# A change to a kernel

A Trainium2 kernel in raw Bass. Each change is traced through the code before it is run; then its result is given, and at the end why.

## The inputs

The reference program's inputs, by name, type and shape:

~~~text
x: float32 [6250, 256]
src: int32 [100000]
dst: int32 [100000]
edge_type_16: int32 [100000]
L0_gnn_relvectors: float32 [16, 256]
L0_gnn_w_ih: float32 [768, 256]
L0_gnn_w_hh: float32 [768, 256]
L0_gnn_b_ih: float32 [768]
L0_gnn_b_hh: float32 [768]
L0_ffn_sW1: float32 [256, 256]
L0_ffn_sb1: float32 [256]
L0_ffn_sW2: float32 [256, 128]
L0_ffn_sb2: float32 [128]
L0_ffn_sW3: float32 [128, 256]
L0_ffn_sb3: float32 [256]
L0_ffn_eW1: float32 [4, 256, 128]
L0_ffn_eb1: float32 [4, 128]
L0_ffn_eW2: float32 [4, 128, 64]
L0_ffn_eb2: float32 [4, 64]
L0_ffn_eW3: float32 [4, 64, 256]
L0_ffn_eb3: float32 [4, 256]
L0_ffn_gW: float32 [256, 4]
L0_ffn_gb: float32 [4]
L1_gnn_W: float32 [256, 256]
L1_gnn_b: float32 [256]
L1_ffn_Wr: float32 [256, 8]
L1_ffn_br: float32 [8]
L1_ffn_ln_g: float32 [8, 256]
L1_ffn_ln_b: float32 [8, 256]
L1_ffn_W1: float32 [8, 256, 1024]
L1_ffn_b1: float32 [8, 1024]
L1_ffn_W2: float32 [8, 1024, 256]
L1_ffn_b2: float32 [8, 256]
~~~

## The kernel

This version passes the check below. Parts that the changes do not touch are left out, as marked.

~~~python
from contextlib import ExitStack
import concourse.bass as bass
from concourse import mybir
F32 = mybir.dt.float32
F16 = mybir.dt.float16
FR = mybir.dt.float32r
I32 = mybir.dt.int32
ALU = mybir.AluOpType
ACT = mybir.ActivationFunctionType
AX = mybir.AxisListType.X
ds = bass.ds
P = 128
N = 6250
D = 256
# ... lines 15 to 17 left out
NT = (N + P - 1) // P
NPAD = NT * P
GW = 4
GROUPS = NT // GW
SIZES = [1] + [GW] * (GROUPS - 1) + [GW // 2] * 2
LAST = len(SIZES) - 1
W = GW * P
EP, EJ = 112, 7
# ... lines 26 to 29 left out
LANDED = 4
BLOCKS = CHUNKS // U
PASS = -(-(BLOCKS + M) // M) * M
# ... lines 33 to 38 left out
BIG = float(1 << 20)
EPS = 1e-5
H = 1024
HC = H // P
# ... lines 43 to 45 left out
TT = 256
SUB = TT // P
CAP = NPAD + TT
ECOLS = CAP // P
LCOLS = E1 * ECOLS + SUB
# ... lines 51 to 53 left out
CREDIT = 1
LOOP = "the loop's bounds and the edge windows keep it inside"
def program(nc, a, out):
    assert NT == GROUPS * GW + 1 and EP * EJ * P >= NE and BLOCKS % LANDED == 0 and BLOCKS % 2 == 0 and M == MH and PASS % M == 0
    def narrow(value, low, high):
        return nc.s_assert_within(value, low, high, skip_runtime_bounds_check_because=LOOP)
    with ExitStack() as ctx:
        def sem(name):
            return ctx.enter_context(nc.semaphore(name))
        def sb(name, shape, dt, where=None):
            return (where or ctx).enter_context(nc.sbuf_tensor(name, shape, dt))
        bank = [ctx.enter_context(nc.psum_tensor(f"bank{i}", [P, 512], F32)) for i in range(8)]
        free_after = nc.dram_tensor("free_after", (NT, PASS), I32).ap()
# ... lines 67 to 73 stand in the diff
        ones = sb("ones", [P, P], F32)
        eps = sb("eps", [P, 1], F32)
        eps_scaled = sb("eps_scaled", [P, 1], F32)
        unscale = sb("unscale", [P, P], F32)
        zeros = sb("zeros", [P, D], F32)
        inv_deg = sb("inv_deg", [P, NT], F32)
        place = sb("place", [P, NT * 2], I32)
        to_list = sb("to_list", [P, LCOLS], I32)
        from_list = sb("from_list", [P, LCOLS], I32)
        lists = sb("lists", [1, 3 * E1 + 1], I32)
        ts_idx = sb("ts_idx", [P, GW, E1], F32)
        def x_cols(first, count):
            return x_res[:, ds(first * D, count * D)]
# ... lines 87 to 89 left out
        srcT = sb("srcT", [P, CHUNKS], I32, graph)
        windows = sb("windows", [1, 3 * NT], I32, graph)
        passes = sb("passes", [1, 1], I32, graph)
        frees = sb("frees", [1, PASS], I32, graph)
        early = sb("early", [1, NT], I32, graph)
        tbase = sb("tbase", [P, NT], F32, graph)
        iota_row = sb("iota_row", [P, P], F16, graph)
        zlhs = zeros[:, 0:P // 2].bitcast(F16)
        zrhs = zeros[:, 0:2 * D // 2].bitcast(F16)
# ... lines 99 to 105 left out
        def settled(eng):
            eng.sem_inc(waits_passed, 1)
        def halves(w):
            return [(half, 2 * half, min(2, w - 2 * half)) for half in range((w + 1) // 2)]
        class Chain:
            def __init__(self, eng, name, per):
                self.eng, self.sem, self.per = eng, sem(name), per
            def begin(self, round_):
                base = round_ * self.per
                self.base, self.n = base if isinstance(base, int) else self.eng.snap(base), 0
            def link(self, instruction):
                self.n += 1
                instruction.then_inc(self.sem, 1)
                self.eng.wait_ge(self.sem, self.base + self.n)
            def end(self):
                assert self.n <= self.per, self.n
                if self.n < self.per:
                    self.eng.sem_inc(self.sem, self.per - self.n)
# ... lines 124 to 134 left out
        def ln_variance(dve, chain, var_ready, w, w0, stats_, mean_var_):
            settled(dve)
            for i in range(w):
                last = nc.vector.bn_stats(stats_[:, i, :], x_cols(w0 + i, 1))
            chain.link(last)
            settled(dve)
# ... lines 141 to 146 left out
        def ln_apply(w0, w, out_=None, mean_var_=None, rstd_=None):
            out_, mean_var_, rstd_ = out_ or h4, mean_var_ or mean_var, rstd_ or rstd
            for i in range(w):
                last = nc.vector.tensor_scalar(out_[:, i, :], x_cols(w0 + i, 1), mean_var_[:, i, 0:1],
# ... lines 151 to 259 left out
        with nc.Block() as block:
            @block.sync
            def _(sp):
                sp.wait_ge(edges_clear, 1)
# ... lines 264 to 275 left out
                sp.dma_start(x_res[0:N - (NT - 1) * P, (NT - 1) * D:NT * D],
                             a["x"][(NT - 1) * P:N, :]).then_inc(x_tail_loaded, 16)
                sp.sem_inc(s_left, CREDIT + 1)
                sp.wait_ge(lohi_ready, 2)
                sp.dma_start(free_after[:, :], free_i[0:NT, :]).then_inc(free_stored, 16)
                def store(g, w, buffers):
                    part_ = buffers[5]
                    sp.wait_ge(s_lo, TURN_CREDIT + 2 * g + (2 if w > 1 else 1))
                    sp.dma_start(table1[ds(g * W, w * P), :].rearrange("(t p) d -> p t d", p=P),
                                 part_[:, 0:w, :]).then_inc(s_out, 16)
                    sp.wait_ge(s_out, 16 * g + 16)
                    sp.sem_inc(s_left, 1)
                table1_groups(sp, lambda g, w, buffers: [lambda: store(g, w, buffers)])
                sp.wait_ge(free_stored, 16)
            @block.gpsimd
            def _(pool):
                nc.gpsimd.iota(iw[0][:, :], pattern=[[1, P]], base=0, channel_multiplier=0).then_inc(iotas, 1)
                nc.gpsimd.iota(iw[1][:, :], pattern=[[-P, NT]], base=(NT - 1) * P, channel_multiplier=0).then_inc(iotas, 1)
                nc.gpsimd.iota(iw[2][:, :], pattern=[[-P, NT], [0, EJ]], base=(NT - 1) * P, channel_multiplier=0).then_inc(iotas, 1)
                nc.gpsimd.iota(iw[3][:, :], pattern=[[-1, EJ]], base=CHUNKS - 1, channel_multiplier=-EJ).then_inc(iotas, 1)
                nc.gpsimd.iota(iw[4][:, :], pattern=[[0, GW], [1, E1]], base=0, channel_multiplier=0).then_inc(iotas, 1)
                nc.gpsimd.iota(upto_i[:, :], pattern=[[1, PASS]], base=0, channel_multiplier=0).then_inc(iotas, 1)
                nc.gpsimd.iota(base_i[:, :], pattern=[[1, PASS]], base=MH - M + 1, channel_multiplier=PASS).then_inc(iotas, 1)
# ... lines 299 to 302 left out
                nc.gpsimd.memset(zeros[:, :], 0.0).then_inc(consts_ready, 1)
# ... lines 304 to 310 left out
                nc.gpsimd.affine_select(out=mirror[:, :], in_=mirror[:, :], compare_op=ALU.not_equal, fill=1.0,
                                        base=1 - EP, pattern=[[1, EP]], channel_multiplier=1).then_inc(consts_ready, 1)
                nc.gpsimd.affine_select(out=unscale[:, :], in_=unscale[:, :], compare_op=ALU.not_equal, fill=1.0 / SCALE,
                                        base=0, pattern=[[-1, P]], channel_multiplier=1)
                nc.gpsimd.affine_select(out=ident[:, :], in_=ident[:, :], compare_op=ALU.not_equal, fill=1.0,
                                        base=0, pattern=[[-1, P]], channel_multiplier=1).then_inc(consts_ready, 1)
                nc.gpsimd.affine_select(out=ustrict[:, :], in_=ones[:, :], compare_op=ALU.is_gt, fill=0.0,
                                        base=0, pattern=[[1, P]], channel_multiplier=-1).then_inc(consts_ready, 1)
            @block.scalar
            def _(act):
                n = 0
                def load(dst, src):
                    nonlocal n
                    n += 1
                    act.dma_start(dst, src, allow_slow_non_contiguous=True).then_inc(loads_done, 16)
# ... lines 326 to 355 left out
                def stages(g, w, buffers):
                    _, mean_var_, stdev_, _, h4_, part_ = buffers
                    def high():
                        for half, lo, k in halves(w):
                            act.wait_ge(s_h, g + 1)
                            act.wait_ge(s_left, g + CREDIT)
# ... lines 362 to 365 left out
                act.sem_inc(s_lo, TURN_CREDIT)
                act.sem_inc(s_hi, TURN_CREDIT)
# ... lines 368 to 382 left out
            def _(dve):
# ... lines 384 to 439 left out
                first, last, seen, bump, nth, top, spare_a, spare_b = (tables[:, k, :] for k in range(8))
# ... lines 441 to 613 left out
        def pool_chunks(pool, q, run):
            count = pool.value_load(passes[0:1, 0:1], min_val=1, max_val=NT)
            with pool.Fori(0, count) as p:
# ... lines 617 to 619 left out
                def ready(i, blocks):
                    pool.wait_ge(q.landed[i % LANDED],
                                 p * (BLOCKS // LANDED * 16 * U) + (i // LANDED + 1) * (16 * U))
                    pool.sem_inc(q.rows_ready, blocks)
# ... lines 624 to 627 left out
                for i in range(BLOCKS):
                    for s in range(U):
# ... lines 630 to 632 left out
                        nc.gpsimd.indirect_dma_start(
                            out=rows[:, k % (M * U), 0:ROW], out_offset=None, in_=q.table,
                            in_offset=bass.IndirectOffsetOnAxis(srcT[:, k:k + 1], axis=0)).then_inc(q.landed[i % LANDED], 16)
# ... lines 636 to 646 left out
        def dve_onehots_of(dve, q, t, j0, j1):
            before = dve.snap(window_first(dve, t) + t)
            first = narrow(dve.value_load(windows[0:1, ds(t + 2 * NT, 1)]), 0, PASS)
            base = tbase[:, ds(t, 1)]
# ... lines 651 to 669 left out
        def pe_window(pe, q, t, acc):
            first = window_first(pe, t)
# ... lines 672 to 749 left out
        S = {n: sem("d_" + n) for n in names}
# ... lines 751 to 854 left out
        def pe_d4(pe, g, w):
            n = w * P
            pe.wait_ge(S["gates_ready"], g + 1)
# ... lines 858 to 960 left out
        def act_d5(act, g, w):
# ... lines 962 to 966 left out
            act.wait_ge(S["lo_done"], CREDIT + 2 * g + 2)
# ... lines 968 to 1009 left out
        def dve_d2(dve, chain, g, w):
# ... lines 1011 to 1016 left out
            if not (isinstance(g, int) and g == 0):
                dve.wait_ge(S["hi_done"], CREDIT + 2 * g)
            ln_apply(first_tile(g), w).then_inc(S["h1_ready"], 1)
        def dve_d3(dve, chain, g, w):
# ... lines 1021 to 1042 left out
            dve.sem_inc(S["gates_ready"], 1)
# ... lines 1044 to 1067 left out
        def dve_d5(dve, chain, g, w):
            for half, lo, k in halves(w):
                dve.wait_ge(S["hi_done"], CREDIT + 2 * g + half + 1)
# ... lines 1071 to 1075 left out
        def act_empty(act, g, i):
# ... lines 1077 to 1081 left out
            nc.scalar.activation(red4[:, slot, :], summed(t)[:, 0:D], ACT.Copy).then_inc(S["high_out"], 1)
# ... lines 1083 to 1089 left out
        def dve_empty(dve, g, i):
            t = first_window(g) + i
            dve.wait_ge(q1.done, t + 1)
            dve.wait_ge(S["high_out"], t + 1)
# ... lines 1094 to 1097 left out
        def run_graph(gather, steps, eng):
# ... lines 1099 to 1107 left out
            for g in range(3, LAST - 1):
# ... lines 1109 to 1113 left out
            for g in (LAST - 1, LAST):
                for i in range(GW):
                    steps[i](g - 1, size(g - 1))
                    if i in ((0, 2) if g < LAST else (0, 3)):
# ... lines 1118 to 1120 left out
            for i in range(GW):
                steps[i](LAST, size(LAST))
                if i == 0:
                    steps[GW](LAST - 1, size(LAST - 1))
            steps[GW](LAST, size(LAST))
# ... lines 1126 to 1137 left out
        with nc.Block() as block:
# ... lines 1139 to 1142 left out
            def _(pe):
                pe.sem_inc(q1.used, MH)
# ... lines 1145 to 1147 left out
            def _(act):
                act.sem_inc(S["hi_done"], CREDIT)
                act.sem_inc(S["lo_done"], CREDIT)
                act.dma_start(spare[:, 0:1], zeros[:, 0:1], allow_slow_non_contiguous=True).then_inc(S["table2_out"], 16)
                run_graph(lambda g, i: act_emptied1(act, g, i),
                          [lambda g, w, f=f: f(act, g, w) for f in (act_d1, act_d2, act_d3, act_d4, act_d5)], act)
                act.wait_ge(S["table2_out"], 16 * (LAST + 2))
# ... lines 1155 to 1163 left out
        ffn = ctx.enter_context(ExitStack())
        W1 = sb("W1", [P, C, H], F32, ffn)
        W2 = sb("W2", [P, HC, D], F32, ffn)
        W1_high, W1_low = ([sb(f"W1_{n}0", [P, C, H], FR, ffn)] for n in ("high", "low"))
        W2_high, W2_low = ([sb(f"W2_{n}0", [P, HC, D], FR, ffn)] for n in ("high", "low"))
        b2 = [sb(f"b2_{b}", [P, D], F32, ffn) for b in range(2)]
# ... lines 1170 to 1176 stand in the diff
            raw = ((W1[:, :, :], a["L1_ffn_W1"][ds(e, 1), :, :].rearrange("a (c p) h -> p (a c) h", p=P)),
                   (W2[:, :, :], a["L1_ffn_W2"][ds(e, 1), :, :].rearrange("a (c p) h -> p (a c) h", p=P)))
            small = ((b1[b][:, :], a["L1_ffn_b1"][ds(e, 1), :].rearrange("a (c p) -> p (a c)", p=P)),
                     (b2[b][:, :], a["L1_ffn_b2"][ds(e, 1), :].to_broadcast([P, D])),
                     (lng[b][:, 0:C], a["L1_ffn_ln_g"][ds(e, 1), :].rearrange("a (c p) -> p (a c)", p=P)),
# ... lines 1182 to 1186 left out
        def load_raw(eng, e):
            for dst, src in expert_loads(0, e)[0]:
                eng.dma_start(dst, src, allow_slow_non_contiguous=True).then_inc(X[first_expert(e) + "raw_loaded"], 16)
        def load_small(eng, b, e):
            for dst, src in expert_loads(b, e)[1]:
                eng.dma_start(dst, src, allow_slow_non_contiguous=True).then_inc(X[first_expert(e) + "small_loaded"], 16)
# ... lines 1193 to 1208 left out
        layer1 = ctx.enter_context(ExitStack())
        rows, onehot, spare, stats, mean_var, stdev, rstd = layer_buffers(1, layer1)
        f1 = router_buffers("f1", layer1, E1)
        xnT = sb("xnT", [P, C, W], F32, layer1)
        sums4 = sb("sums4", [P, GW, D], F32, layer1)
        sumsT = sb("sumsT", [P, C, W], F32, layer1)
        gcn_b = sb("gcn_b", [P, D], F32, layer1)
        filled = sb("filled", [P, NT], F32, layer1)
        chosen = sb("chosen", [P, GW, E1], F32, layer1)
        rank = sb("rank", [P, GW, E1], F32, layer1)
        total = sb("total", [P, GW, E1], F32, layer1)
        region = sb("region", [P, E1], F32, layer1)
        count = sb("count", [P, E1], F32, layer1)
        pos_f = sb("pos_f", [P, GW, 2], F32, layer1)
        pos = sb("pos", [P, 2 * GW], I32, layer1)
        high = sb("high", [P, 2 * GW], I32, layer1)
        high_f = sb("high_f", [P, 2 * GW], F32, layer1)
        low_f = sb("low_f", [P, 2 * GW], F32, layer1)
# ... lines 1227 to 1238 stand in the diff
            for c in range(C):
                for i in range(w):
                    last = nc.tensor.transpose(bank[c][:, i * P:(i + 1) * P], sums4[:, i, c * P:(c + 1) * P],
                                               ident[:, :])
# ... lines 1243 to 1266 left out
        def pe_e2(pe, g, w):
            flat = chosen[:, 0:w, :].rearrange("p t e -> p (t e)")
            pe.wait_ge(R["chosen_ready"], g + 1)
            nc.tensor.matmul(bank[2][:, W // 4:W // 4 + w * E1], ustrict[:, :], flat, start=True, stop=True)
            nc.tensor.matmul(bank[2][:, W // 2:W // 2 + w * E1], ones[:, :], flat, start=True, stop=True).then_inc(R["rank_ps"], 1)
        def pe_e3(pe, g, w):
            first, last_ = isinstance(g, int) and g == 0, isinstance(g, int) and g == LAST
            for k in range(2 * w):
                pe.wait_ge(R["lists_hot"], first_window(g) * 2 + k + 1)
                nc.tensor.matmul(bank[3][:, 0:LCOLS - SUB], lowhot[:, k, :], highhot[:, k, :],
                                 start=first and k == 0, stop=last_ and k == 2 * w - 1,
                                 skip_group_check=True).then_inc(R["listed"], 1)
# ... lines 1279 to 1292 left out
        def act_e3(act, g, w):
            act.wait_ge(R["xn_ready"], g + 1)
            act.wait_ge(R["gates_ready"], g + 1)
            act.dma_start(normal[ds(first_tile(g) * P, w * P), :].rearrange("(t p) d -> p t d", p=P),
                          xn[:, 0:w, :]).then_inc(R["xn_out"], 16)
        def dve_e1(dve, chain, g, w):
# ... lines 1299 to 1305 left out
            for i in range(w):
                t = first_tile(g) + i
                last = nc.vector.scalar_tensor_tensor(x_cols(t, 1), gcn_b[:, :], filled[:, ds(t, 1)], x_cols(t, 1),
                                                      ALU.mult, ALU.add)
            chain.link(last)
            for half, lo, k in halves(w):
                dve.wait_ge(R["gcn_ps"], 2 * g + half + 1)
                for i in range(lo, lo + k):
                    t = first_tile(g) + i
                    last = nc.vector.scalar_tensor_tensor(
                        x_cols(t, 1), bank[half][:, (i - lo) * D:(i - lo + 1) * D], inv_deg[:, ds(t, 1)], x_cols(t, 1),
# ... lines 1317 to 1319 left out
            if not (isinstance(g, int) and g == 0):
                dve.wait_ge(R["xn_out"], 16 * g)
                dve.wait_ge(R["xnT_ps"], g)
            ln_apply(first_tile(g), w, xn[:, :, 0:D]).then_inc(R["xn_ready"], 1)
        def dve_e2(dve, chain, g, w):
# ... lines 1325 to 1336 left out
            nc.vector.tensor_tensor(gate1, eq[0], m1.unsqueeze(2).to_broadcast([P, w, E1]), ALU.mult)
            chain.link(nc.vector.tensor_tensor(gate2, eq[1], m2.unsqueeze(2).to_broadcast([P, w, E1]), ALU.mult))
            nc.vector.tensor_tensor(xn[:, 0:w, D:NROW], gate1, gate2, ALU.add).then_inc(R["gates_ready"], 1)
        def dve_e3(dve, chain, g, w):
            eq = [f1[k][:, 0:w, :] for k in ("eq1", "eq2")]
            dve.wait_ge(R["rank_ps"], g + 1)
            nc.vector.tensor_copy(rank[:, 0:w, :], bank[2][:, W // 4:W // 4 + w * E1].rearrange("p (t e) -> p t e", e=E1))
            chain.link(nc.vector.tensor_copy(total[:, 0:w, :], bank[2][:, W // 2:W // 2 + w * E1].rearrange("p (t e) -> p t e", e=E1)))
# ... lines 1345 to 1355 left out
            chain.link(nc.vector.scalar_tensor_tensor(low_f[:, 0:2 * w], high_f[:, 0:2 * w], -float(P), flat,
                                                      ALU.mult, ALU.add))
            if isinstance(g, int) and g == 0:
                dve.wait_ge(R["cols_ready"], 2)
            else:
                dve.wait_ge(R["listed"], first_window(g) * 2)
            for k in range(2 * w):
                nc.vector.tensor_scalar(lowhot[:, k, :], iota_row[:, :], low_f[:, k:k + 1], None, ALU.is_equal)
                nc.vector.tensor_scalar(highhot[:, k, :], iota_cols[:, 0:LCOLS - SUB], high_f[:, k:k + 1],
                                        place_f[:, ds(first_tile(g) * 2 + k, 1)], ALU.is_equal,
                                        ALU.mult).then_inc(R["lists_hot"], 1)
            chain.end()
        def evacuate2(dve, g, i):
# ... lines 1369 to 1371 left out
            dve.wait_ge(R["high_out"], t + 1)
            nc.vector.tensor_tensor(sums4[:, slot_of(g, i), :], sums4[:, slot_of(g, i), :], acc[:, D:ROW],
                                    ALU.add).then_inc(q2.evacuated, 1)
        def act_high_out(act, g, i):
            t = first_window(g) + i
            acc = BANKS2[i] if not (isinstance(t, int) and t == 0) else BANKS2[GW - 1]
            act.wait_ge(q2.done, t + 1)
            if not (isinstance(g, int) and g == 0):
                act.wait_ge(R["sumsT_ps"], g)
            nc.scalar.activation(sums4[:, slot_of(g, i), :], acc[:, 0:D], ACT.Copy).then_inc(R["high_out"], 1)
# ... lines 1382 to 1401 stand in the diff
                pe.sem_inc(q2.used, MH)
                steps = [lambda g, w: pe_e0(pe, g, w), lambda g, w: pe_e1(pe, g, w), lambda g, w: pe_e2(pe, g, w), lambda g, w: pe_e3(pe, g, w), nothing]
                run_graph(lambda g, i: pe_windows(pe, q2, g, i, BANKS2), steps, pe)
            @block.scalar
            def _(act):
                act.dma_start(gcn_b[:, :], a["L1_gnn_b"].rearrange("(j p) -> j p", j=1).to_broadcast([P, D]),
                              allow_slow_non_contiguous=True).then_inc(R["gcn_b_loaded"], 16)
# ... lines 1409 to 1413 left out
                act.wait_ge(R["xn_out"], 16 * (LAST + 1))
            @block.vector
            def _(dve):
                start = Chain(dve, "count_chain", 32)
                start.begin(0)
                nc.vector.tensor_scalar(filled[:, :], inv_deg[:, :], -1.0, 1.0, ALU.mult,
                                        ALU.add).then_inc(R["filled_ready"], 1)
# ... lines 1421 to 1430 stand in the diff
                rows_i, tiles_i = lists[0:1, 0:E1], lists[0:1, E1:2 * E1]
                start.link(nc.vector.tensor_tensor(rows_i, count[0:1, :], region[0:1, :], ALU.subtract))
                start.link(nc.vector.tensor_scalar(tiles_i, rows_i, float(TT - 1), float(TILES_MIN * TT), ALU.add, ALU.max))
                start.link(nc.vector.tensor_single_scalar(tiles_i, tiles_i, TT.bit_length() - 1, ALU.arith_shift_right))
                start.link(nc.vector.memset(lists[0:1, 2 * E1:2 * E1 + 1], 0))
                for e in range(E1):
                    start.link(nc.vector.tensor_tensor(lists[0:1, 2 * E1 + e + 1:2 * E1 + e + 2],
                                                       lists[0:1, 2 * E1 + e:2 * E1 + e + 1],
# ... lines 1439 to 1458 stand in the diff
        hid_high, hid_low = (sb(f"hid_{n}", [P, HC, TT], FR, ffn) for n in ("high", "low"))
        b2_of_tile = sb("b2_of_tile", [P, SUB, D], F32, ffn)
# ... lines 1461 to 1473 stand in the diff
                    e = pair * 2 + b
                    if before_expert:
                        before_expert(b, e, pair)
                    tiles = eng.value_load(lists[0:1, ds(e + E1, 1)], min_val=TILES_MIN, max_val=NPAD // TT + 1)
                    first = eng.value_load(lists[0:1, ds(e + 2 * E1, 1)], min_val=0, max_val=E1 * (NPAD // TT + 1))
                    for j, step in enumerate(beside):
                        body(b, e, j, eng.snap(first + j), lambda: step(b, e, pair))
                    with eng.Fori(len(beside), tiles) as j:
                        body(b, e, j, eng.snap(first + j), lambda: None)
                    if after_expert:
                        after_expert(b, e, pair)
        def all_tiles(eng):
            return eng.value_load(lists[0:1, 3 * E1:3 * E1 + 1], min_val=TILES_MIN * E1, max_val=E1 * (NPAD // TT + 1))
        def weights_ready(eng):
            return lambda b, e, pair: eng.wait_ge(X["weights_ready"], e * 2 + 2)
        def expert_ready(eng):
            def ready(b, e, pair):
                eng.wait_ge(X["weights_ready"], e * 2 + 2)
                eng.wait_ge(X["first_small_loaded"], 16 * SMALL)
                eng.wait_ge(X["small_loaded"], e * (16 * SMALL) + CREDIT)
# ... lines 1494 to 1500 left out
        with nc.Block() as block:
            @block.sync
            def _(sp):
                sp.sem_inc(X["small_loaded"], CREDIT)
                load_raw(sp, 1)
                with sp.Fori(0, E1 // 2) as pair:
                    for b in range(2):
                        e = pair * 2 + b
                        sp.wait_ge(X["expert_done"], e + CREDIT)
                        settled(sp)
                        def next_small():
                            sp.wait_ge(X["weights_ready"], e * 2 + 4)
                            settled(sp)
                            load_small(sp, 1 - b, narrow(e + 1, 1, E1 - 1))
# ... lines 1515 to 1522 stand in the diff
                def shift_to(n, at):
                    shift.begin(n)
                    pool.wait_ge(X["y_ready"], n * SUB + 1)
                    settled(pool)
                    for newer, older in ((to_mid[:, :], to_old), (to_new[:, :], to_mid), (to_list[:, at], to_new)):
                        shift.link(nc.gpsimd.tensor_copy(older[:, :], newer))
                        settled(pool)
# ... lines 1530 to 1538 stand in the diff
                            out=xs[:, s, :], out_offset=None, in_=normal,
                            in_offset=bass.IndirectOffsetOnAxis(rows_of[:, s:s + 1], axis=0)).then_inc(X["xs_loaded"], 16)
                def store(n):
                    for s in range(SUB):
# ... lines 1543 to 1567 stand in the diff
                def turn_tile(n):
                    pe.wait_ge(X["xs_loaded"], n * (16 * SUB) + 16 * SUB)
                    for c in range(C):
                        for s in range(SUB):
                            o = c * TT + s * P
# ... lines 1573 to 1581 left out
                def tile(b, e, j, n, step):
                    pe.wait_ge(X["xe_ready"], n + 1)
                    for hc in range(HC):
                        if hc % 2 == 0:
                            pe.wait_ge(X["gelu_done"], n * HC + hc + 2)
                        o = (hc % 2) * TT
                        for c in range(C):
                            block_ = slice(hc * P, (hc + 1) * P)
                            last = halves_product(bank[1 + hc // 2][:, o:o + TT],
                                                  (W1_high[b][:, c, block_], W1_low[b][:, c, block_]),
                                                  (xe_high[:, c, :], xe_low[:, c, :]), c == 0, c == C - 1)
                        if hc % 2 == 1:
                            last.then_inc(X["g1_ps"], 1)
                    turn_tile(n + 1)
                    pe.wait_ge(X["y_ready"], n * SUB + 2 * SUB)
                    for hc in range(HC):
                        if hc % 2 == 0:
                            pe.wait_ge(X["hid_ready"], n * PAIRS + hc // 2 + 1)
                        for s in range(SUB):
                            tokens = slice(s * P, (s + 1) * P)
                            last = halves_product(bank[5 + s][:, 0:D], (hid_high[:, hc, tokens], hid_low[:, hc, tokens]),
                                                  (W2_high[b][:, hc, :], W2_low[b][:, hc, :]), hc == 0, hc == HC - 1)
                    last.then_inc(X["y_ps"], 1)
                def expert_end(b, e, pair):
                    nc.tensor.matmul(bank[7][:, 0:P], zeros[:, 0:P], zeros[:, 0:P], start=True,
                                     stop=True).then_inc(X["expert_done"], 1)
                for s in range(SUB):
                    last = nc.tensor.matmul(bank[5 + s][:, 0:D], zeros[:, 0:P], zeros[:, 0:D], start=True, stop=True)
                last.then_inc(X["y_ps"], 1)
                pe.sem_inc(X["xs_turned"], CREDIT)
                pe.sem_inc(X["expert_done"], CREDIT)
# ... lines 1613 to 1615 left out
            def _(act):
                act.sem_inc(X["gelu_done"], HC)
                def tile(b, e, j, n, step):
                    for pair in range(PAIRS):
                        act.wait_ge(X["g1_ps"], n * PAIRS + pair + 1)
                        for hc in (2 * pair, 2 * pair + 1):
                            o = (hc % 2) * TT
                            nc.scalar.activation(hid[:, hc, :], bank[1 + pair][:, o:o + TT], ACT.Gelu,
                                                 bias=b1[b][:, hc:hc + 1]).then_inc(X["gelu_done"], 1)
                        act.wait_ge(X["gelu_done"], n * HC + HC + 2 * pair + 2)
                        both = slice(2 * pair, 2 * pair + 2)
                        nc.scalar.activation(hid_high[:, both, :], hid[:, both, :], ACT.Copy).then_inc(X["hid_high"], 1)
# ... lines 1628 to 1634 stand in the diff
                    dve.wait_ge(X["y_ps"], n + 1)
                    dve.wait_ge(X["y_out"], n * (16 * SUB) + 16 * SUB)
                    dve.wait_ge(X["b2_known"], n * KNOWN + KNOWN)
                    for s in range(SUB):
                        nc.vector.scalar_tensor_tensor(ys[:, s, :], bank[5 + s][:, 0:D], share_of_tile[:, s:s + 1],
                                                       b2_of_tile[:, s, :], ALU.mult, ALU.add).then_inc(X["y_ready"], 1)
                def tile(b, e, j, n, step):
                    dve.wait_ge(X["xs_turned"], CREDIT + n + 1)
                    dve.wait_ge(X["b2_known"], n * KNOWN + KNOWN)
                    settled(dve)
                    nc.vector.tensor_copy(share[:, :], xs[:, :, ds(e + D, 1)].rearrange("p s a -> p (s a)")).then_inc(X["share_taken"], 1)
                    for c in range(C):
                        last = nc.vector.tensor_scalar(xe[:, c, :], bank[0][:, c * TT:(c + 1) * TT], lng[b][:, c:c + 1],
                                                       lng[b][:, C + c:C + c + 1], ALU.mult, ALU.add)
                    last.then_inc(X["xe_high"], 1)
                    dve.wait_ge(X["xe_high"], 2 * n + 1)
                    nc.vector.tensor_copy(xe_high[:, :, :], xe[:, :, :]).then_inc(X["xe_high"], 1)
                    dve.wait_ge(X["xe_high"], 2 * n + 2)
                    nc.vector.tensor_tensor(xe_low[:, :, :], xe[:, :, :], xe_high[:, :, :].bitcast(F32),
# ... lines 1654 to 1671 stand in the diff
                nc.vector.memset(b2_of_tile[:, :, :], 0.0).then_inc(X["b2_known"], KNOWN - 1)
                nc.vector.memset(share_of_tile[:, :], 0.0).then_inc(X["b2_known"], 1)
                def second_rest(rest):
                    return lambda b, e, pair: unless_last(dve, b, pair, lambda: rest(dve, 1 - b, e + 1))
                expert_tiles(dve, tile, expert_ready(dve),
# ... lines 1677 to 1679 left out
        ffn.close()
# ... lines 1681 to 1685 left out
def kernel(**inputs):
# ... lines 1687 to 1692 left out
    for name in _INS:
        v = _np.ascontiguousarray(inputs[name])
        arrays[f"in_{name}_dram"] = v
        args[name] = nc.dram_tensor(f"in_{name}_dram", v.shape, _mybir.dt.from_np(v.dtype), kind="ExternalInput").ap()
    out = nc.dram_tensor("out_0_dram", (N, D), _mybir.dt.float32, kind="ExternalOutput").ap()
# ... lines 1698 to 1700 left out
~~~

## The check

Each version is built for the chip and then run in the instruction-level simulator with its race detector on. The run must end, and the outputs must be finite and agree with the reference within bounds. A version can fail by a data race, a semaphore race, a deadlock, NaN or inf, wrong values, a read of memory that it has not written, or a refusal by the build. The simulator fills memory that was never written with NaN and refuses most reads of bytes that still belong to an earlier tile.

## Change 1, to the kernel above

~~~diff
--- before.py
+++ after.py
@@ -67,7 +67,6 @@
         table1 = nc.dram_tensor("table1", (NPAD, PARTS * D), F16).ap()
         table2 = nc.dram_tensor("table2", (NPAD, PARTS * D), F16).ap()
         normal = nc.dram_tensor("normal", (NPAD, NROW), F32).ap()
-        totals = nc.dram_tensor("totals", (NPAD + TT, D), F32).ap()
         x_res = sb("x_res", [P, NT * D], F32)
         ident = sb("ident", [P, P], F32)
         ustrict = sb("ustrict", [P, P], F32)
@@ -1170,7 +1169,7 @@
         b1 = [sb(f"b1_{b}", [P, HC], F32, ffn) for b in range(2)]
         lng = [sb(f"lng_{b}", [P, 2 * C], F32, ffn) for b in range(2)]
         names = ("raw_loaded small_loaded first_raw_loaded first_small_loaded high_ready weights_ready b2_known xs_loaded xs_turned share_taken rows_known xe_high "
-                 "xe_ready g1_ps gelu_done hid_high hid_ready y_ps y_ready y_out expert_done totals_begun all_out copied_out").split()
+                 "xe_ready g1_ps gelu_done hid_high hid_ready y_ps y_ready y_out expert_done out_begun base_loaded base_used rows_begun").split()
         X = {n: sem("x_" + n) for n in names}
         SMALL = 4
         def expert_loads(b, e):
@@ -1227,12 +1226,12 @@
         place_f = sb("place_f", [P, NT * 2], F32, layer1)
         xn = sb("xn", [P, GW, NROW], F32, layer1)
         iota_cols = sb("iota_cols", [P, LCOLS], F32, layer1)
-        spare_to = sb("spare_to", [P, LCOLS], F32, layer1)
+        past_end = sb("past_end", [P, LCOLS], F32, layer1)
         lowhot = sb("lowhot", [P, 2 * GW, P], F32, layer1)
         highhot = sb("highhot", [P, 2 * GW, LCOLS - SUB], F32, layer1)
         q2 = Gather("g2", table2, False)
         names = ("gcn_b_loaded filled_ready sumsT_ps sumsT_sb gcn_ps var std xn_ready xnT_ps xnT_sb logit_ps lg_ready ex_ready chosen_ready rank_ps "
-                 "cols_ready spares_ready xn_out lists_hot listed high_out gates_ready").split()
+                 "cols_ready xn_out lists_hot listed high_out gates_ready").split()
         R = {n: sem("r_" + n) for n in names}
         def pe_e0(pe, g, w):
             pe.wait_ge(q2.evacuated, first_window(g) + w)
@@ -1382,20 +1381,19 @@
         with nc.Block() as block:
             @block.sync
             def _(sp):
-                sp.dma_start(totals[NPAD:NPAD + TT, :].rearrange("(s p) d -> p s d", p=P),
-                             zeros[:, :].unsqueeze(1).to_broadcast([P, SUB, D])).then_inc(X["totals_begun"], 16)
                 sp.wait_ge(q2.done, NT)
                 for g in range(LAST + 1):
                     t, w = first_tile(g), size(g)
                     sp.wait_ge(R["xn_ready"], g + 1)
-                    sp.dma_start(totals[t * P:(t + w) * P, :].rearrange("(t p) d -> p t d", p=P),
-                                 x_cols(t, w).rearrange("p (t d) -> p t d", d=D)).then_inc(X["totals_begun"], 16)
+                    if t + w < NT:
+                        sp.dma_start(out[t * P:(t + w) * P, :].rearrange("(t p) d -> p t d", p=P),
+                                     x_cols(t, w).rearrange("p (t d) -> p t d", d=D)).then_inc(X["out_begun"], 16)
+                    else:
+                        sp.dma_start(out[t * P:N, :], x_cols(t, w)[0:N - t * P, :]).then_inc(X["out_begun"], 16)
             @block.gpsimd
             def _(pool):
                 nc.gpsimd.iota(from_list[:, :], pattern=[[1, LCOLS]], base=0,
                                channel_multiplier=0).then_inc(R["cols_ready"], 1)
-                nc.gpsimd.iota(to_list[:, :], pattern=[[0, LCOLS // SUB], [1, SUB]], base=NPAD,
-                               channel_multiplier=SUB).then_inc(R["spares_ready"], 1)
                 pool_chunks(pool, q2, 3)
             @block.tensor
             def _(pe):
@@ -1421,10 +1419,9 @@
                 start.link(nc.vector.tensor_scalar(region[:, :], ts_idx[:, 0, :], float(CAP), None, ALU.mult))
                 start.link(nc.vector.tensor_copy(count[:, :], region[:, :]))
                 dve.wait_ge(R["cols_ready"], 1)
-                dve.wait_ge(R["spares_ready"], 1)
                 nc.vector.tensor_copy(iota_cols[:, :], from_list[:, :])
-                nc.vector.tensor_copy(place_f[:, :], place[:, :]).then_inc(R["cols_ready"], 1)
-                start.link(nc.vector.tensor_copy(spare_to[:, :], to_list[:, :]))
+                start.link(nc.vector.tensor_copy(place_f[:, :], place[:, :]))
+                dve.sem_inc(R["cols_ready"], 1)
                 chain = Chain(dve, "layer1_chain", 64)
                 run_graph(dve_gather(dve, q2, evacuate2),
                           [lambda g, w, f=f: f(dve, chain, g, w) for f in (dve_e1, dve_e2, dve_e3)] + [nothing, nothing], dve)
@@ -1439,20 +1436,21 @@
                                                        lists[0:1, E1 + e:E1 + e + 1], ALU.add))
                 listed = bank[3][:, 0:LCOLS - SUB]
                 all_, empty = slice(0, LCOLS - SUB), slice(LCOLS - SUB, LCOLS)
-                nc.vector.tensor_copy(to_list[:, empty], spare_to[:, empty])
+                nc.vector.memset(to_list[:, empty], NPAD)
                 nc.vector.memset(from_list[:, empty], 0)
                 dve.wait_ge(R["listed"], 2 * NT)
-                nc.vector.scalar_tensor_tensor(spare_to[:, all_], listed, 0.0, spare_to[:, all_], ALU.is_equal, ALU.mult)
+                nc.vector.tensor_scalar(past_end[:, all_], listed, 0.0, float(NPAD), ALU.is_equal, ALU.mult)
                 start.link(nc.vector.tensor_scalar(from_list[:, all_], listed, 1.0, 0.0, ALU.subtract, ALU.max))
-                nc.vector.tensor_tensor(to_list[:, all_], from_list[:, all_], spare_to[:, all_], ALU.add)
+                nc.vector.tensor_tensor(to_list[:, all_], from_list[:, all_], past_end[:, all_], ALU.add)
         layer1.close()
         for halves_, name, shape in ((W1_high, "W1_high1", [P, C, H]), (W1_low, "W1_low1", [P, C, H]),
                                      (W2_high, "W2_high1", [P, HC, D]), (W2_low, "W2_low1", [P, HC, D])):
             halves_.append(sb(name, shape, FR, ffn))
         xs = sb("xs", [P, SUB, NROW], F32, ffn)
         ys = sb("ys", [P, SUB, D], F32, ffn)
-        rows_of, to_new, to_mid, to_old = (sb(name, [P, SUB], I32, ffn) for name in
-                                           ("rows_of", "to_new", "to_mid", "to_old"))
+        rows_of, rows_before, to_new, to_mid, to_old = (sb(name, [P, SUB], I32, ffn) for name in
+                                                        ("rows_of", "rows_before", "to_new", "to_mid", "to_old"))
+        base = sb("base", [P, SUB, D], F32, ffn)
         xe = sb("xe", [P, C, TT], F32, ffn)
         xe_high, xe_low = (sb(f"xe_{n}", [P, C, TT], FR, ffn) for n in ("high", "low"))
         hid = sb("hid", [P, HC, TT], F32, ffn)
@@ -1461,13 +1459,6 @@
         share, share_of_tile = (sb(name, [P, SUB], F32, ffn) for name in ("share", "share_of_tile"))
         PAIRS = HC // 2
         KNOWN = SUB + 1
-        def copied_out(eng, first, last):
-            eng.wait_ge(X["all_out"], 1)
-            for r0 in range(first, last, W):
-                r1 = min(r0 + W, last)
-                k = GW if r1 - r0 == W else 1
-                eng.dma_start(out[r0:r1, :].rearrange("(p k) d -> p (k d)", k=k),
-                              totals[r0:r1, :].rearrange("(p k) d -> p (k d)", k=k)).then_inc(X["copied_out"], 16)
         def expert_tiles(eng, body, before_expert=None, beside=(), after_expert=None):
             with eng.Fori(0, E1 // 2) as pair:
                 for b in range(2):
@@ -1515,8 +1506,6 @@
                         unless_last(sp, b, pair, next_small)
                         with sp.If(pair < E1 // 2 - 1):
                             load_raw(sp, narrow(e + 2, 2, E1 - 1))
-                copied_out(sp, 0, GROUPS // 2 * W)
-                sp.wait_ge(X["copied_out"], 16 * (GROUPS + 1))
             @block.gpsimd
             def _(pool):
                 shift = Chain(pool, "to_chain", 3)
@@ -1530,9 +1519,14 @@
                 def load(n, at):
                     pool.wait_ge(X["xs_turned"], n + CREDIT)
                     pool.wait_ge(X["share_taken"], n + CREDIT)
+                    pool.wait_ge(X["base_used"], n + CREDIT)
+                    pool.wait_ge(X["base_loaded"], n * (16 * SUB) + 16)
+                    settled(pool)
+                    nc.gpsimd.tensor_copy(rows_before[:, :], rows_of[:, :]).then_inc(X["rows_known"], 1)
+                    pool.wait_ge(X["rows_known"], n * 2 + 1)
                     settled(pool)
                     nc.gpsimd.tensor_copy(rows_of[:, :], from_list[:, at]).then_inc(X["rows_known"], 1)
-                    pool.wait_ge(X["rows_known"], n + 1)
+                    pool.wait_ge(X["rows_known"], n * 2 + 2)
                     settled(pool)
                     for s in range(SUB):
                         nc.gpsimd.indirect_dma_start(
@@ -1543,25 +1537,38 @@
                         pool.wait_ge(X["y_ready"], n * SUB + s + 1)
                         settled(pool)
                         nc.gpsimd.indirect_dma_start(
-                            out=totals, out_offset=bass.IndirectOffsetOnAxis(to_old[:, s:s + 1], axis=0),
-                            in_=ys[:, s, :], in_offset=None, compute_op=ALU.add).then_inc(X["y_out"], 16)
+                            out=out, out_offset=bass.IndirectOffsetOnAxis(to_old[:, s:s + 1], axis=0),
+                            in_=ys[:, s, :], in_offset=None, bounds_check=N - 1, oob_is_err=False).then_inc(X["y_out"], 16)
+                def load_base(n):
+                    pool.wait_ge(X["y_out"], n * (16 * SUB) + 16 * SUB)
+                    settled(pool)
+                    for s in range(SUB):
+                        nc.gpsimd.indirect_dma_start(
+                            out=base[:, s, :], out_offset=None, in_=out,
+                            in_offset=bass.IndirectOffsetOnAxis(rows_before[:, s:s + 1], axis=0),
+                            bounds_check=N - 1, oob_is_err=False).then_inc(X["base_loaded"], 16)
                 def tile(b, e, j, n, step):
                     at = ds(narrow(pool.snap(e * ECOLS + j * SUB), 0, LCOLS - SUB), SUB)
                     load(n, at)
                     shift_to(n, at)
-                    pool.wait_ge(X["totals_begun"], 16 * (LAST + 2))
+                    pool.wait_ge(X["out_begun"], 16 * (LAST + 1))
                     settled(pool)
                     store(n)
+                    load_base(n)
+                nc.gpsimd.memset(rows_of[:, :], 0).then_inc(X["rows_begun"], 1)
+                pool.dma_start(base[:, 0, 0:1], zeros[:, 0:1], allow_slow_non_contiguous=True).then_inc(X["base_loaded"], 16)
+                pool.wait_ge(X["rows_begun"], 1)
                 expert_tiles(pool, tile)
                 n = all_tiles(pool)
                 last_at = slice(LCOLS - SUB, LCOLS)
                 load(n, last_at)
                 shift_to(n, last_at)
                 store(n)
+                load_base(n)
                 shift_to(n + 1, last_at)
                 store(n + 1)
                 pool.wait_ge(X["y_out"], n * (16 * SUB) + 2 * 16 * SUB)
-                pool.sem_inc(X["all_out"], 1)
+                pool.wait_ge(X["base_loaded"], n * (16 * SUB) + 16 * SUB + 16)
                 pool.wait_ge(X["xs_loaded"], n * (16 * SUB) + 16 * SUB)
             @block.tensor
             def _(pe):
@@ -1628,7 +1635,6 @@
                     step()
                 expert_tiles(act, tile, expert_ready(act), (lambda b, e, pair: unless_last(
                     act, b, pair, lambda: act_split(act, 1 - b, e + 1)),))
-                copied_out(act, GROUPS // 2 * W, N)
             @block.vector
             def _(dve):
                 def results_out(n):
@@ -1654,18 +1660,23 @@
                                             ALU.subtract).then_inc(X["xe_ready"], 1)
                     step()
                     results_out(n)
-                    dve.wait_ge(X["y_ready"], n * SUB + 2 * SUB)
-                    dve.wait_ge(X["share_taken"], CREDIT + n + 1)
-                    for s in range(SUB):
-                        nc.vector.tensor_scalar(b2_of_tile[:, s, :], b2[b][:, :], share[:, s:s + 1], None,
-                                                ALU.mult).then_inc(X["b2_known"], 1)
-                    nc.vector.tensor_copy(share_of_tile[:, :], share[:, :]).then_inc(X["b2_known"], 1)
                     for pair in range(PAIRS):
                         dve.wait_ge(X["hid_high"], n * PAIRS + pair + 1)
                         both = slice(2 * pair, 2 * pair + 2)
                         nc.vector.tensor_tensor(hid_low[:, both, :], hid[:, both, :], hid_high[:, both, :].bitcast(F32),
                                                 ALU.subtract).then_inc(X["hid_ready"], 1)
+                    dve.wait_ge(X["y_ready"], n * SUB + 2 * SUB)
+                    dve.wait_ge(X["share_taken"], CREDIT + n + 1)
+                    dve.wait_ge(X["base_loaded"], n * (16 * SUB) + 2 * 16 * SUB + 16)
+                    for s in range(SUB):
+                        last = nc.vector.scalar_tensor_tensor(b2_of_tile[:, s, :], b2[b][:, :], share[:, s:s + 1],
+                                                              base[:, s, :], ALU.mult, ALU.add)
+                        last.then_inc(X["b2_known"], 1)
+                    nc.vector.tensor_copy(share_of_tile[:, :], share[:, :]).then_inc(X["b2_known"], 1)
+                    dve.wait_ge(X["b2_known"], n * KNOWN + 2 * KNOWN)
+                    dve.sem_inc(X["base_used"], 1)
                 dve.sem_inc(X["share_taken"], CREDIT)
+                dve.sem_inc(X["base_used"], CREDIT + 1)
                 nc.vector.tensor_copy(to_new[:, :], to_list[:, LCOLS - SUB:LCOLS])
                 nc.vector.tensor_copy(to_mid[:, :], to_list[:, LCOLS - SUB:LCOLS])
                 nc.vector.memset(ys[:, :, :], 0.0).then_inc(X["y_ready"], SUB)
~~~

### Trace

1. Hunks in order.
 - `totals` (DRAM) goes. In X, `totals_begun all_out copied_out` become `out_begun base_loaded base_used rows_begun`; R loses `spares_ready`.
 - `spare_to` becomes `past_end`, same shape.
 - SP writes x_cols to `out` with a tail branch; the zero write of spare rows and the `to_list` iota go.
 - The `cols_ready` increment moves behind a link.
 - `to_list[:, empty]` becomes NPAD; empty slots get row 0 plus NPAD.
 - `rows_before` and `base` are added; `copied_out` goes.
 - Pool: a `rows_before` copy, a bounded plain scatter to `out`, `load_base`.
 - DVE: the b2 block moves behind `hid_low` and adds `base`.

2. SP copy. NT = 49, so GROUPS = 12, SIZES = [1, eleven 4s, 2, 2] and LAST = 13. Does the tail branch fit? `x_cols(t, w)[0:N - t * P, :]` is legal only for w = 1: at t = 48 it is 6250 - 6144 = 106 partitions by 256 columns, matching `out[6144:6250]`. If the last group (w = 2) reached it with t = 47, it would ask for 234 partitions. `first_tile` is left out, but the iotas use `pattern=[[-P, NT]]` with `base=(NT - 1) * P`, so window 0 belongs to the highest nodes and group 0 has size 1. That points to t = 48 for g = 0. For g = 13, t = 0 and w = 2, hence the regular branch. Fourteen DMAs give 16 * 14 = `16 * (LAST + 1)`.

3. Lists. `cols_ready` gets 1 from the iota and 1 after the link on `place_f`; `iota_cols` was copied earlier on the strict FIFO, and the DVE reads it only much later, behind more links. `past_end[:, all_]` is fully written before the add reads it. The linked `from_list` instruction stands between them and is waited for. A listed value v gives from = to = v - 1; an empty slot gives from 0, to 6272. The empty columns get 6272 by an I32 memset. Every written column is covered before `to_new` and `to_mid` copy it in the next block.

4. Scatter bound. 6272 > N - 1 = 6249, so empty slots are dropped; `oob_is_err=False` allows that. Real rows inside one tile are distinct, since a token appears once per expert, so a plain write has no duplicates. Is the sum across experts still right without accumulate? This rests on the base order, followed next.

5. Pool order. `to_old` at store(n) belongs to tile n-2: stores 0 and 1 carry NPAD, store(2) carries tile 0. load(n) copies `rows_of` (tile n-1) into `rows_before`, then fetches rows of n. load_base(n) therefore reads tile n-1's rows, after `y_out` >= 32n + 32, which means stores 0..n are complete, tile n-2's results included. So tile n-1 sees every earlier tile's sum.

6. First trip. `rows_of` is memset and `rows_begun` waited; `base_loaded` is 16 from the small DMA. load(0) waits for 16, so that write to `base` has landed before load_base(0). rows_known: waits 1 and 2 against two increments; trip n has 2n+1 and 2n+2. load_base(0) gathers row 0 into all of `base`, after `out_begun` has reached 224, so all bytes of `base` are written. Could a padding token, row 6250 to 6271, leave a hole later? Its gather is skipped, but older finite values remain and its result is dropped by the same bound.

7. DVE wait. In tile m it needs `base_loaded` >= 32m + 80. After load_base(k) the count is 16 + 32(k+1), so k = m+1: m = 0 needs 80, reached by load_base(1), which reads tile 0's rows. m = 5 needs 240 = 16 + 32*7, load_base(6). The final tile m = T-1 needs 32T + 48, supplied by the load_base(T) after the loop.

8. Deadlock? load(m+1) waits `xs_turned` m+2 (turn of tile m, done in PE tile m-1 or before the loop by the credit pattern; the initial turn is in left-out lines), `share_taken` m+2 (taken at the start of DVE tile m), `base_used` m+2 (starts at 2, so tile m-1 finished), and `base_loaded` 32m + 48 (load_base(m)). shift_to and store(m+1) need `y_ready` up to 2m + 4, given by results_out(m), which stands before the DVE wait. results_out(m) needs `y_ps` m+1, the product of tile m-1. PE tile m needs `hid_ready`, now produced before the wait. No circle is visible.

9. Overwriting `base`. load_base(n) replaces tile n-2's values. load(n) waited `base_used` >= n+1, reached when tile n-2 ended; that increment follows the wait `n * KNOWN + 2 * KNOWN` for its own three b2_known increments, so the reads are complete. Overshoot of base_loaded is excluded too: load(m+2) needs base_used m+3, after DVE tile m passed its wait. `rows_before` is rewritten only after base_loaded shows the preceding gather landed.

10. Store against base read. store(n+1) could overwrite rows load_base(n) reads. In the loop load(n+1) waits 32n + 48. At the end there is no load before store(T+1), but it needs `y_ready` from results_out(T), which comes after DVE tile T-1 passed the wait on load_base(T). Ordered.

11. Moved DVE block. `hid_low` was preceded by waits on y_ready, share_taken and b2. Its own hazard is PE reading the old `hid_low`; results_out(n) waits `y_ps` n+1, issued after the last matmul of tile n-1. `b2_of_tile` is rewritten behind y_ready 2n + 4, after results_out(n) read it. `share` is reused only after b2_known 3n + 3. `b2[1-b]` reload by SP waits on weights_ready, raised by a DVE step after the previous tile's full b2_known wait.

12. Removed waits. `all_out` and `copied_out` guarded only the copy. Pool ends with y_out 32T + 64 for T+2 stores and base_loaded 32T + 48, so `out` is complete.

13. Legality and space. b2, `base` and `b2_of_tile` are SBUF F32 starting at partition 0; indirect DMAs are on Pool and F32 both ways. `base` adds 2048 bytes per partition; weights at 80 KiB, x_res at 49 KiB and hid at 24 KiB leave tens of KiB below about 208. Semaphores: X +1, R -1.

14. Weighing: the riskiest access is the base gather from `out` between two plain scatters; `pool.wait_ge(X["y_out"], n * (16 * SUB) + 16 * SUB)` closes the earlier side and base_loaded the later. Remaining doubt lies in the unseen `first_tile` and in dropped rows still completing their semaphore. The forecast is a pass.

Verdict before the run: it passes the check (chance of passing: 83 in 100).

### Result

The version passed the check.

## Why change 1 passed

A near version failed with a data race:

~~~text
RaceCondition: Single-core race (core 0)
WRITE(rows_before) without proper synchronization with prior op READ(rows_before) that updates x_base_loaded to 16, but this WRITE only waited on x_base_loaded >= 0.
Prior Instruction I-42290 :  PL DMACopy out=[dt.float32@base_set:[[512, 128], [1, 256]]] in=[dt.float32@out_0_dram_set:[[256, 6250], [1, 256]], dt.int32@rows_before_set:[[2, 128], [1, 1]], R[Pool_val_6249_42288]] queue=qPoolDynamic mode=Copy oob_is_err=False cce_op=AluOpType.bypass single_packet=False ant_dge_precooked=False  update:S[x_base_loaded]+=16
[cut]
~~~

From that version to this one:

~~~diff
--- before.py
+++ after.py
@@ -1521,4 +1521,5 @@
                     pool.wait_ge(X["share_taken"], n + CREDIT)
                     pool.wait_ge(X["base_used"], n + CREDIT)
+                    pool.wait_ge(X["base_loaded"], n * (16 * SUB) + 16)
                     settled(pool)
                     nc.gpsimd.tensor_copy(rows_before[:, :], rows_of[:, :]).then_inc(X["rows_known"], 1)
@@ -1556,4 +1557,5 @@
                     load_base(n)
                 nc.gpsimd.memset(rows_of[:, :], 0).then_inc(X["rows_begun"], 1)
+                pool.dma_start(base[:, 0, 0:1], zeros[:, 0:1], allow_slow_non_contiguous=True).then_inc(X["base_loaded"], 16)
                 pool.wait_ge(X["rows_begun"], 1)
                 expert_tiles(pool, tile)
@@ -1567,5 +1569,5 @@
                 store(n + 1)
                 pool.wait_ge(X["y_out"], n * (16 * SUB) + 2 * 16 * SUB)
-                pool.wait_ge(X["base_loaded"], n * (16 * SUB) + 16 * SUB)
+                pool.wait_ge(X["base_loaded"], n * (16 * SUB) + 16 * SUB + 16)
                 pool.wait_ge(X["xs_loaded"], n * (16 * SUB) + 16 * SUB)
             @block.tensor
@@ -1666,5 +1668,5 @@
                     dve.wait_ge(X["y_ready"], n * SUB + 2 * SUB)
                     dve.wait_ge(X["share_taken"], CREDIT + n + 1)
-                    dve.wait_ge(X["base_loaded"], n * (16 * SUB) + 2 * 16 * SUB)
+                    dve.wait_ge(X["base_loaded"], n * (16 * SUB) + 2 * 16 * SUB + 16)
                     for s in range(SUB):
                         last = nc.vector.scalar_tensor_tensor(b2_of_tile[:, s, :], b2[b][:, :], share[:, s:s + 1],
~~~

The easiest place to break is `rows_before`. Pool overwrites it in `load(n)`, while the asynchronous gathers of `load_base(n - 1)` may still be reading it as their offsets.

`base_used` does not cover trip 1. It starts at `CREDIT + 1` = 2, and `load(1)` asks for 2. `share_taken` asks only that tile 0 took its share. From trip 2 on, `base_used >= n + 1` means DVE tile n - 2 ended. In the near version that tile had waited for `base_loaded` 32n, so those loads were ordered.

The near version's message fits trip 1: the prior READ "updates x_base_loaded to 16", the first gather of `load_base(0)`, yet the WRITE "only waited on x_base_loaded >= 0". The pair is therefore likely `load_base(0)` against `load(1)`.

This version adds `pool.wait_ge(X["base_loaded"], n * (16 * SUB) + 16)`. The small DMA into `base` supplies the first 16, so `load(0)` passes. `load(1)` needs 48 = 16 + 32, both gathers complete. The final Pool wait and the DVE wait each gain 16 to match.

The DMA page of the Trainium skill gives the rule: only the full completion count says that a DMA is finished. The message confirms the missing wait.

The trace in hindsight. The forecast was right. Step 9 decided it: "`rows_before` is rewritten only after base_loaded shows the preceding gather landed". It gave no number there, but step 8 had the count, 32m + 48 for `load(m+1)`. The closing step ranked the gather from `out` as riskiest; the near run points to the offset buffer.



Step 2 leaned on the unseen `first_tile`. In step 10 the call of `results_out` for the last n, and in step 11 the `weights_ready` increments, stand in left-out lines. The pass settles in the simulator the doubts about `first_tile` and about dropped rows still completing their semaphore. A chip run: not run.

To carry over. When an indirect DMA's offset buffer is rewritten on each trip, check that the rewrite waits for the previous gather's full completion count, and test the first trips separately, since start credits can satisfy a consumer semaphore that orders only later trips.
